# A change to a kernel

A Trainium2 kernel in Tile for eight cores. Each change is traced through the code before it is run; then its result is given, and at the end why.

## The inputs

From the reference program:

~~~python
kernel_name = 'mk_conv_attn_hybrid_d2_conv_nchw512_r4_dbc99f'
~~~

The reference program's inputs, by name, type and shape, before any split over the cores:

~~~text
x: bfloat16 [16, 128, 28, 28]
L0_conv_dw_w: bfloat16 [128, 1, 3, 3]
L0_conv_dw_b: bfloat16 [128]
L0_conv_bn1_g: bfloat16 [128]
L0_conv_bn1_b: bfloat16 [128]
L0_conv_bn1_m: bfloat16 [128]
L0_conv_bn1_v: bfloat16 [128]
L0_conv_pw_w: bfloat16 [128, 128, 1, 1]
L0_conv_pw_b: bfloat16 [128]
L0_conv_bn2_g: bfloat16 [128]
L0_conv_bn2_b: bfloat16 [128]
L0_conv_bn2_m: bfloat16 [128]
L0_conv_bn2_v: bfloat16 [128]
L1_attn_Wq: bfloat16 [128, 128]
L1_attn_Wk: bfloat16 [128, 128]
L1_attn_Wv: bfloat16 [128, 128]
L1_ffn_Wr: bfloat16 [128, 8]
L1_ffn_W1: bfloat16 [8, 128, 512]
L1_ffn_b1: bfloat16 [8, 512]
L1_ffn_W2: bfloat16 [8, 512, 128]
L1_ffn_b2: bfloat16 [8, 128]
~~~

## The kernel

This version passes the check below.

~~~python
from concourse import mybir
DT = mybir.dt
BF = DT.bfloat16
F32 = DT.float32
F16 = DT.float16
ALU = mybir.AluOpType
ACTF = mybir.ActivationFunctionType
AX = mybir.AxisListType
NB = 2
S = 784
H = 392
C = 98
NC = 4
E = 8
O2 = 512 - H
def input_shard_spec():
    return {"x": (("core_a", "core_b", "hbm"), None, None, None)}
def kernel(tc, ins, outs):
    nc = tc.nc
    out = outs[0]
    with (
        tc.sbuf_pool(name="const", bufs=1) as cp,
        tc.sbuf_pool(name="work", bufs=2) as wp,
        tc.sbuf_pool(name="hid", bufs=4) as hp,
        tc.psum_pool(name="ph", bufs=2) as pph,
        tc.psum_pool(name="pf", bufs=3) as ppf,
        tc.psum_pool(name="py", bufs=1) as ppy,
    ):
        nc.scalar.preload_act_table(ACTF.Gelu)
        xs = [cp.tile([128, S], BF, name=f"xb{b}") for b in range(NB)]
        dww = cp.tile([128, 9], BF, name="dww")
        vec = cp.tile([128, 10], BF, name="vec")
        names = ["dw_b", "bn1_g", "bn1_b", "bn1_m", "bn1_v", "pw_b", "bn2_g", "bn2_b", "bn2_m", "bn2_v"]
        pww = cp.tile([128, 128], BF, name="pww")
        wqkv = cp.tile([128, 3, 128], BF, name="wqkv")
        wr = cp.tile([128, E], BF, name="wr")
        w1 = cp.tile([128, E, 512], BF, name="w1")
        w2 = cp.tile([128, E, 512], BF, name="w2")
        b1p = cp.tile([128, 512], BF, name="b1p")
        b2p = cp.tile([128, 128], BF, name="b2p")
        def ldvec(eng, i):
            eng.dma_start(out=vec[:, i : i + 1], in_=ins["L0_conv_" + names[i]][:].unsqueeze(1))
        nc.sync.dma_start(out=xs[0][:], in_=ins["x"][0].rearrange("c h w -> c (h w)"))
        nc.scalar.dma_start(out=dww[:], in_=ins["L0_conv_dw_w"][:].rearrange("c o h w -> c (o h w)"))
        nc.sync.dma_start(out=xs[1][:], in_=ins["x"][1].rearrange("c h w -> c (h w)"))
        for i in (4, 1, 0):
            ldvec(nc.sync, i)
        for i in (3, 2):
            ldvec(nc.scalar, i)
        nc.scalar.dma_start(out=pww[:], in_=ins["L0_conv_pw_w"][:].rearrange("o c h w -> o (c h w)"))
        def eye(name, dt, diag, rest):
            t = cp.tile([128, 128], dt, name=name)
            nc.gpsimd.memset(t[:], rest)
            nc.gpsimd.affine_select(
                out=t[:], in_=t[:], pattern=[[-1, 128]], compare_op=ALU.not_equal, fill=diag, base=0, channel_multiplier=1
            )
            return t
        ident = eye("ident", BF, 1.0, 0.0)
        gm = cp.tile([128, 32, 4], F32, name="gm")
        nc.gpsimd.memset(gm[:], 0.25)
        nc.gpsimd.affine_select(
            out=gm[:], in_=gm[:], pattern=[[-4, 32], [0, 4]], compare_op=ALU.is_ge, fill=0.0, base=0, channel_multiplier=1
        )
        nc.gpsimd.affine_select(
            out=gm[:], in_=gm[:], pattern=[[4, 32], [0, 4]], compare_op=ALU.is_ge, fill=0.0, base=3, channel_multiplier=-1
        )
        mhalf = cp.tile([128, 8], F32, name="mhalf")
        nc.gpsimd.memset(mhalf[:], -0.5)
        phalf = cp.tile([128, 8], F32, name="phalf")
        nc.gpsimd.memset(phalf[:], 0.5)
        for i in (8, 9, 6, 5, 7):
            ldvec(nc.gpsimd, i)
        nc.gpsimd.memset(b1p[:], 0.0)
        nc.gpsimd.memset(b2p[:], 0.0)
        cen = eye("cen", BF, 127.0 / 128.0, -1.0 / 128.0)
        cen16 = eye("cen16", F16, 127.0 / 128.0, -1.0 / 128.0)
        jn = cp.tile([128, 1], BF, name="jn")
        nc.gpsimd.memset(jn[:], 1.0 / 128.0)
        sel = cp.tile([128, E, 128], BF, name="sel")
        nc.gpsimd.memset(sel[:], 0.0)
        nc.gpsimd.affine_select(
            out=sel[:], in_=sel[:], pattern=[[-1, E], [0, 128]], compare_op=ALU.not_equal, fill=1.0 / 128.0, base=0,
            channel_multiplier=1,
        )
        msk = cp.tile([C, 3, 4, C], BF, name="msk")
        nc.gpsimd.memset(msk[:], 1.0)
        for k, q in ((0, 0), (1, 0), (1, 3), (2, 0)):
            nc.gpsimd.affine_select(
                out=msk[:, k, q, :], in_=msk[:, k, q, :], pattern=[[1, C]], compare_op=ALU.is_ge, fill=0.0, base=0,
                channel_multiplier=-1,
            )
        gpads = []
        for u in range(4):
            gp_ = cp.tile([C, NC, 128], BF, name=f"gpad{u}")
            nc.gpsimd.memset(gp_[:], 0.0)
            gpads.append(gp_)
        for i, n in enumerate(["Wq", "Wk", "Wv"]):
            nc.sync.dma_start(out=wqkv[:, i, :], in_=ins["L1_attn_" + n][:, :])
        nc.sync.dma_start(out=b1p[:E, :], in_=ins["L1_ffn_b1"][:, :])
        for q in range(4):
            nc.sync.dma_start(out=w1[:, 2 * q : 2 * q + 2, :], in_=ins["L1_ffn_W1"][2 * q : 2 * q + 2].rearrange("e d h -> d e h"))
        nc.sync.dma_start(out=wr[:], in_=ins["L1_ffn_Wr"][:, :])
        nc.sync.dma_start(out=b2p[:E, :], in_=ins["L1_ffn_b2"][:, :])
        for q in range(4):
            nc.sync.dma_start(
                out=w2[:, 2 * q : 2 * q + 2, :],
                in_=ins["L1_ffn_W2"][2 * q : 2 * q + 2].rearrange("e (p c) d -> p e (c d)", c=4),
            )
        def power(o, i, ex):
            nc.gpsimd.tensor_tensor(o, i, ex[: i.shape[0], : i.shape[1]], op=ALU.pow)
        def halves(ps):
            return [ps[:, O2:512], ps[:, 512 : 512 + H]]
        def hs_(t, h):
            return t[:, h * H : (h + 1) * H]
        dwf = cp.tile([128, 9], F32, name="dwf")
        nc.vector.tensor_copy(dwf[:], dww[:])
        dg = cp.tile([128, 9, 128], BF, name="dg")
        taps = [4, 0, 1, 2, 3, 5, 6, 7, 8]
        for t in taps:
            nc.vector.tensor_scalar(dg[:, t, :], ident[:], dwf[:, t : t + 1], None, op0=ALU.mult)
        nws = cp.tile([128, 1], F32, name="nws")
        nc.vector.tensor_reduce(nws[:], dwf[:], axis=AX.X, op=ALU.add, negate=True)
        vf = cp.tile([128, 10], F32, name="vf")
        sc = cp.tile([128, 2], F32, name="sc")
        bi = cp.tile([128, 2], F32, name="bi")
        def fold_bn(k):
            o = 5 * k
            nc.vector.tensor_copy(vf[:, o : o + 5], vec[:, o : o + 5])
            ve = cp.tile([128, 1], F32, name=f"ve{k}")
            nc.vector.tensor_scalar(ve[:], vf[:, o + 4 : o + 5], 1e-5, None, op0=ALU.add)
            rs = cp.tile([128, 1], F32, name=f"rs{k}")
            power(rs[:], ve[:], mhalf)
            dlt = cp.tile([128, 1], F32, name=f"dl{k}")
            nc.vector.tensor_sub(dlt[:], vf[:, o : o + 1], vf[:, o + 3 : o + 4])
            nc.vector.tensor_mul(sc[:, k : k + 1], rs[:], vf[:, o + 1 : o + 2])
            nc.vector.scalar_tensor_tensor(
                out=bi[:, k : k + 1], in0=dlt[:], scalar=sc[:, k : k + 1], in1=vf[:, o + 2 : o + 3], op0=ALU.mult, op1=ALU.add
            )
        pwt = cp.tile([128, 128], BF, name="pwt")
        wqk = cp.tile([128, 2, 128], BF, name="wqk")
        wv = cp.tile([128, 128], BF, name="wv")
        wrc = cp.tile([128, E], F16, name="wrc")
        w1f = cp.tile([128, E, 512], F16, name="w1f")
        def prep_pw():
            ps = ppf.tile([128, 512], F32, name="f")
            tp = ps[:].bitcast(BF)
            nc.tensor.transpose(tp[:, 0:128], pww[:], ident[:])
            nc.vector.tensor_copy(pwt[:], tp[:, 0:128])
        def prep_qkv():
            ps = ppf.tile([128, 512], F32, name="f")
            tp = ps[:].bitcast(BF)
            for i in range(3):
                nc.tensor.transpose(tp[:, 128 * i : 128 * (i + 1)], wqkv[:, i, :], ident[:])
            nc.vector.tensor_scalar(wqk[:], tp[:, 0:256].rearrange("p (a b) -> p a b", a=2), 4.0, None, op0=ALU.mult)
            nc.vector.tensor_copy(wv[:], tp[:, 256:384])
        def prep_w1(q):
            ps = pph.tile([128, 1024], F32, name="h")
            for k in range(2):
                o = ps[:, 512 * k : 512 * (k + 1)]
                nc.tensor.matmul(o, lhsT=cen[:], rhs=w1[:, 2 * q + k, :], start=True, stop=False)
                nc.tensor.matmul(o, lhsT=sel[:, 2 * q + k, :], rhs=b1p[:], start=False, stop=True)
            o_ = w1f[:, 2 * q : 2 * q + 2, :].rearrange("p a b -> p (a b)")
            if q % 2 == 0:
                nc.scalar.activation(o_, ps[:], ACTF.Identity)
            else:
                nc.vector.tensor_copy(o_, ps[:])
        def prep_wr():
            ps = ppf.tile([128, 512], F32, name="f")
            nc.tensor.matmul(ps[:, 0:E], lhsT=cen[:], rhs=wr[:], start=True, stop=True)
            nc.vector.tensor_copy(wrc[:], ps[:, 0:E])
        xps = [cp.tile([128, S], F16, name=f"xp{b}") for b in range(NB)]
        def stage_a(b):
            xb = xs[b]
            x3 = xb[:].rearrange("p (h w) -> p h w", h=28)
            st = wp.tile([128, 2, 6], F32, name="st")
            for h in range(2):
                nc.vector.bn_stats(st[:, h, :], hs_(xb, h))
            mv = wp.tile([128, 2], F32, name="mv")
            nc.vector.bn_aggr(mv[:], st[:].rearrange("p a b -> p (a b)"))
            nc.vector.scalar_tensor_tensor(
                out=mv[:, 1:2], in0=mv[:, 0:1], scalar=mv[:, 0:1], in1=mv[:, 1:2], op0=ALU.mult, op1=ALU.add
            )
            psc = pph.tile([128, 1024], F32, name="h")
            o3 = [o.rearrange("p (a b) -> p a b", a=14) for o in halves(psc)]
            for hf in range(2):
                for t in taps:
                    dy, dx = divmod(t, 3)
                    r0, r1 = max(14 * hf, 1 - dy), min(14 * hf + 14, 29 - dy)
                    c0, c1 = max(0, 1 - dx), min(28, 29 - dx)
                    nc.tensor.matmul(
                        o3[hf][:, r0 - 14 * hf : r1 - 14 * hf, c0:c1],
                        lhsT=dg[:, t, :],
                        rhs=x3[:, r0 + dy - 1 : r1 + dy - 1, c0 + dx - 1 : c1 + dx - 1],
                        start=(t == 4),
                        stop=False,
                        skip_group_check=True,
                    )
            yield
            psg = ppf.tile([128, 512], F32, name="f")
            nc.tensor.matmul(psg[:, 0:2], lhsT=gm[:].rearrange("p a b -> p (a b)"), rhs=mv[:], start=True, stop=True)
            gs = wp.tile([128, 4], F32, name="gs")
            nc.vector.tensor_copy(gs[:, 0:2], psg[:, 0:2])
            mb = wp.tile([128, 1], BF, name="mb")
            nc.vector.tensor_copy(mb[:], psg[:, 0:1])
            nc.vector.scalar_tensor_tensor(
                out=gs[:, 2:3], in0=gs[:, 0:1], scalar=gs[:, 0:1], in1=gs[:, 1:2], op0=ALU.mult, op1=ALU.subtract
            )
            nc.vector.tensor_scalar(gs[:, 3:4], gs[:, 2:3], -1.0, 1e-5, op0=ALU.mult, op1=ALU.add)
            rstd = wp.tile([128, 1], F32, name="rstd")
            power(rstd[:], gs[:, 3:4], mhalf)
            if b == 0:
                fold_bn(0)
            for hf in range(2):
                todo = []
                r = 0 if hf == 0 else 13
                for dx in range(3):
                    todo.append(((0 if hf == 0 else 6) + dx, o3[hf][:, r, :], 28))
                for side in range(2):
                    cc = 0 if side == 0 else 27
                    for dy in range(3):
                        a, z = 0, 14
                        if hf == 0 and dy == 0:
                            a = 1
                        if hf == 1 and dy == 2:
                            z = 13
                        todo.append((3 * dy + 2 * side, o3[hf][:, a:z, cc], z - a))
                for k, (t, o, n) in enumerate(todo):
                    nc.tensor.matmul(
                        o, lhsT=dg[:, t, :], rhs=mb[:, 0:1].to_broadcast([128, n]), start=False, stop=(k == len(todo) - 1),
                        skip_group_check=True,
                    )
            sb = wp.tile([128, 3], F32, name="sb")
            nc.vector.tensor_mul(sb[:, 0:1], rstd[:], sc[:, 0:1])
            nc.vector.tensor_mul(sb[:, 1:2], gs[:, 0:1], nws[:])
            nc.vector.scalar_tensor_tensor(
                out=sb[:, 2:3], in0=sb[:, 1:2], scalar=sb[:, 0:1], in1=bi[:, 0:1], op0=ALU.mult, op1=ALU.add
            )
            yield
            h1 = wp.tile([128, S], BF, name="h1")
            am = wp.tile([128, 8], F32, name="am")
            for hf, o in enumerate(halves(psc)):
                nc.scalar.activation(hs_(h1, hf), o, ACTF.Relu, bias=sb[:, 2:3], scale=sb[:, 0:1])
                nc.vector.tensor_reduce(am[:, hf : hf + 1], hs_(h1, hf), axis=AX.X, op=ALU.max)
            nc.vector.tensor_scalar(am[:, 2:3], am[:, 0:1], am[:, 1:2], 4.0, op0=ALU.max, op1=ALU.is_ge)
            if b == 0:
                prep_pw()
            pwm = wp.tile([128, 128], BF, name="pwm")
            nc.vector.tensor_scalar(pwm[:], pwt[:], am[:, 2:3], None, op0=ALU.mult)
            yield
            if b == 0:
                fold_bn(1)
            psp = pph.tile([128, 1024], F32, name="h")
            h2 = wp.tile([128, S], F32, name="h2")
            for hf, o in enumerate(halves(psp)):
                nc.tensor.matmul(o, lhsT=pwm[:], rhs=hs_(h1, hf), start=True, stop=True)
                nc.scalar.activation(hs_(h2, hf), o, ACTF.Relu, bias=bi[:, 1:2], scale=sc[:, 1:2])
                nc.vector.tensor_reduce(am[:, 4 + hf : 5 + hf], hs_(h2, hf), axis=AX.X, op=ALU.max)
            nc.vector.tensor_scalar(am[:, 6:7], am[:, 4:5], am[:, 5:6], 0.001, op0=ALU.max, op1=ALU.is_ge)
            yield
            for hf in range(2):
                nc.vector.scalar_tensor_tensor(
                    out=hs_(xps[b], hf), in0=hs_(h2, hf), scalar=am[:, 6:7], in1=hs_(xb, hf), op0=ALU.mult, op1=ALU.add
                )
            yield
        sks = [cp.tile([128, S], BF, name=f"sk{b}") for b in range(NB)]
        svs = [cp.tile([C, 2 * NC, 128], BF, name=f"sv{b}") for b in range(NB)]
        units = {}
        def bcast_rows(ps, col):
            for j in range(NC):
                nc.tensor.matmul(
                    ps[:, j * C : (j + 1) * C], lhsT=col[:, j : j + 1].to_broadcast([C, 128]), rhs=ident[:C, :C],
                    start=True, stop=True,
                )
        def stage_b(b, h):
            u = 2 * b + h
            xp = hs_(xps[b], h)
            sk, sv = sks[b], svs[b]
            f = lambda: ppf.tile([128, 512], F32, name="f")
            ps1 = f()
            nc.tensor.matmul(ps1[:, :H], lhsT=cen16[:], rhs=xp, start=True, stop=True)
            sq = wp.tile([128, H], BF, name="sq")
            nc.scalar.activation(sq[:], ps1[:, :H], ACTF.Square)
            xc = wp.tile([128, H], F16, name="xc")
            nc.vector.tensor_copy(xc[:], ps1[:, :H])
            yield
            ps2 = f()
            for j in range(NC):
                nc.tensor.matmul(ps2[:C, j : j + 1], lhsT=sq[:, j * C : (j + 1) * C], rhs=jn[:], start=True, stop=True)
            sd = wp.tile([C, 3, NC], F32, name="sd")
            nc.vector.tensor_scalar(sd[:, 0, :], ps2[:C, 0:NC], 1e-5, None, op0=ALU.add)
            power(sd[:, 1, :], sd[:, 0, :], phalf)
            stb = wp.tile([C, NC], BF, name="stb")
            nc.vector.tensor_copy(stb[:], sd[:, 1, :])
            nc.vector.tensor_scalar(sd[:, 2, :], sd[:, 1, :], 0.3, None, op0=ALU.mult)
            yield
            ps3 = f()
            bcast_rows(ps3, stb)
            std = wp.tile([128, H], F32, name="std")
            nc.scalar.activation(std[:], ps3[:, :H], ACTF.Identity)
            yield
            sqk = wp.tile([128, H], BF, name="sqk")
            for i, o_ in ((1, hs_(sk, h)), (0, sqk[:])):
                ps = f()
                nc.tensor.matmul(ps[:, :H], lhsT=wqk[:, i, :], rhs=xc[:], start=True, stop=True)
                nc.vector.tensor_tensor(o_, ps[:, :H], std[:], op=ALU.is_ge)
                yield
            psv = f()
            for j in range(NC):
                nc.tensor.matmul(psv[:C, j * 128 : (j + 1) * 128], lhsT=xc[:, j * C : (j + 1) * C], rhs=wv[:], start=True, stop=True)
            nc.vector.tensor_tensor(
                sv[:, NC * h : NC * h + NC, :],
                psv[:C, 0 : NC * 128].rearrange("p (a b) -> p a b", a=NC),
                sd[:, 2, :].unsqueeze(2).to_broadcast([C, NC, 128]),
                op=ALU.is_ge,
            )
            yield
            work = []
            if h == 1:
                mf = wp.tile([C, NC, H], BF, name="mf")
                for j in range(NC):
                    ps = f()
                    nc.tensor.matmul(ps[:C, :H], lhsT=sk[:, j * C : (j + 1) * C], rhs=sqk[:], start=True, stop=True)
                    nc.scalar.activation(mf[:, j, :], ps[:C, :H], ACTF.Sign)
                    work.append((j, 0, NC, mf[:, j, :]))
                    if j % 2:
                        yield
            mt = wp.tile([C, 3, 4, C], BF, name="mt")
            for k, parts in enumerate((((0, 0, 4),), ((1, 0, 3), (3, 3, 1)), ((2, 0, 2),))):
                ps = f()
                n = 0
                for j, p, cnt in parts:
                    nc.tensor.matmul(
                        ps[:C, p * C : (p + cnt) * C],
                        lhsT=sk[:, h * H + j * C : h * H + (j + 1) * C],
                        rhs=sqk[:, j * C : (j + cnt) * C],
                        start=True,
                        stop=True,
                    )
                    work.append((NC * h + j, j, cnt, mt[:, k, p : p + cnt, :].rearrange("p a b -> p (a b)")))
                    n = p + cnt
                nc.vector.scalar_tensor_tensor(
                    out=mt[:, k, :n, :].rearrange("p a b -> p (a b)"),
                    in0=ps[:C, : n * C],
                    scalar=0.1,
                    in1=msk[:, k, :n, :].rearrange("p a b -> p (a b)"),
                    op0=ALU.is_gt,
                    op1=ALU.mult,
                )
            yield
            psa = f()
            for k, (j, i, n, m) in enumerate(work):
                nc.tensor.matmul(
                    psa[:, i * C : (i + n) * C], lhsT=sv[:, j, :], rhs=m, start=(k == 0), stop=(k == len(work) - 1),
                    skip_group_check=True,
                )
            t16 = wp.tile([128, H], F16, name="t16", bufs=3)
            nc.vector.tensor_tensor(t16[:], psa[:, :H], xp, op=ALU.add)
            yield
            ps4 = f()
            nc.tensor.matmul(ps4[:, :H], lhsT=cen16[:], rhs=t16[:], start=True, stop=True)
            sq2 = wp.tile([128, H], BF, name="sq2")
            nc.scalar.activation(sq2[:], ps4[:, :H], ACTF.Square)
            tcs = wp.tile([128, H], F16, name="tcs")
            nc.vector.tensor_copy(tcs[:], ps4[:, :H])
            yield
            ps5 = f()
            for j in range(NC):
                nc.tensor.matmul(ps5[:C, j : j + 1], lhsT=sq2[:, j * C : (j + 1) * C], rhs=jn[:], start=True, stop=True)
            va2 = wp.tile([C, NC], F32, name="va2")
            nc.vector.tensor_scalar(va2[:], ps5[:C, 0:NC], 1e-5, None, op0=ALU.add)
            rs2 = wp.tile([C, NC], BF, name="rs2")
            power(rs2[:], va2[:], mhalf)
            yield
            ps6 = f()
            bcast_rows(ps6, rs2)
            xh = wp.tile([128, H], F16, name="xh")
            nc.vector.tensor_tensor(xh[:], ps6[:, :H], tcs[:], op=ALU.mult)
            xh1 = wp.tile([128, H], F16, name="xh1")
            nc.gpsimd.tensor_scalar(xh1[:], xh[:], 1.0, 1.0, op0=ALU.mult, op1=ALU.add)
            yield
            psl = f()
            for j in range(NC):
                nc.tensor.matmul(psl[:C, j * E : (j + 1) * E], lhsT=xh[:, j * C : (j + 1) * C], rhs=wrc[:], start=True, stop=True)
            L = psl[:C, 0 : NC * E].rearrange("p (a b) -> p a b", a=NC)
            def bc(ap):
                return ap.unsqueeze(2).to_broadcast([C, NC, E])
            m12 = wp.tile([C, 2, NC], F32, name="m12")
            nc.vector.tensor_reduce(m12[:, 0, :], L, axis=AX.X, op=ALU.max)
            e1 = wp.tile([C, NC, E], F32, name="e1")
            nc.vector.tensor_tensor(e1[:], L, bc(m12[:, 0, :]), op=ALU.is_ge)
            l2 = wp.tile([C, NC, E], F32, name="l2")
            nc.vector.scalar_tensor_tensor(out=l2[:], in0=e1[:], scalar=-1e30, in1=L, op0=ALU.mult, op1=ALU.add)
            nc.vector.tensor_reduce(m12[:, 1, :], l2[:], axis=AX.X, op=ALU.max)
            yield
            e2 = wp.tile([C, NC, E], F32, name="e2")
            nc.vector.tensor_tensor(e2[:], l2[:], bc(m12[:, 1, :]), op=ALU.is_ge)
            dd = wp.tile([C, 4, NC], F32, name="dd")
            nc.vector.tensor_sub(dd[:, 0, :], m12[:, 0, :], m12[:, 1, :])
            nc.scalar.activation(dd[:, 1, :], dd[:, 0, :], ACTF.Tanh, scale=0.5)
            nc.vector.tensor_scalar(dd[:, 2, :], dd[:, 1, :], 0.5, 0.5, op0=ALU.mult, op1=ALU.add)
            nc.vector.tensor_scalar(dd[:, 3, :], dd[:, 1, :], -0.5, 0.5, op0=ALU.mult, op1=ALU.add)
            nc.vector.tensor_tensor(e1[:], e1[:], bc(dd[:, 2, :]), op=ALU.mult)
            nc.vector.tensor_tensor(e2[:], e2[:], bc(dd[:, 3, :]), op=ALU.mult)
            g = gpads[u]
            nc.vector.tensor_tensor(g[:, :, :E], e1[:], e2[:], op=ALU.add)
            yield
            pgt = f()
            gtp = pgt[:].bitcast(BF)
            for j in range(NC):
                nc.tensor.transpose(gtp[:, j * C : (j + 1) * C], g[:, j, :], ident[:C, :C])
            gt = wp.tile([128, H], BF, name="gt")
            nc.vector.tensor_copy(gt[:], gtp[:, 0:H])
            scr = nc.dram_tensor(f"gscr{u}", [E, H], BF)
            nc.sync.dma_start(out=scr[:, :], in_=gt[:E, :])
            gb = wp.tile([128, E, H], BF, name="gb")
            nc.sync.dma_start(out=gb[:], in_=scr[:, :].partition_broadcast(128))
            units[u] = (xh1, gt, gb, t16)
            yield
        def stage_c(b, h):
            xh1, gt, gb, t16 = units[2 * b + h]
            py = ppy.tile([128, 512], F32, name="y")
            y = py[:, :H]
            pend = []
            def second(e, cpair, hs):
                hg = hp.tile([128, 2, H], BF, name="hg")
                nc.vector.tensor_tensor(hg[:], hs[:], gb[:, e, :].unsqueeze(1).to_broadcast([128, 2, H]), op=ALU.mult)
                for k in range(2):
                    c = 2 * cpair + k
                    nc.tensor.matmul(
                        y, lhsT=w2[:, e, c * 128 : (c + 1) * 128], rhs=hg[:, k, :], start=(e == 0 and c == 0), stop=False
                    )
            for e in range(E):
                for cpair in range(2):
                    ph = pph.tile([128, 1024], F32, name="h")
                    for k, o in enumerate(halves(ph)):
                        wl = w1f[:, e, :].rearrange("p (h c) -> p c h", c=4)[:, 2 * cpair + k, :]
                        nc.tensor.matmul(o, lhsT=wl, rhs=xh1[:], start=True, stop=True)
                    hs = hp.tile([128, 2, H], BF, name="hs")
                    nc.scalar.activation(hs[:].rearrange("p a b -> p (a b)"), ph[:, O2 : O2 + S], ACTF.Gelu)
                    pend.append((e, cpair, hs))
                    if len(pend) > 2:
                        second(*pend.pop(0))
                    yield
            for p in pend:
                second(*p)
            nc.tensor.matmul(y, lhsT=b2p[:], rhs=gt[:], start=False, stop=True)
            ob = wp.tile([128, H], BF, name="ob")
            nc.vector.tensor_tensor(ob[:], y, t16[:], op=ALU.add)
            every = wp.tile([128, 8, H], BF, name="every")
            with tc.collective(replica_groups=[list(range(8))], shared_outs=[every[:]], sems=1) as cc:
                (recv,) = cc.sems
                cc.remote_dma_broadcast_einops(every[:], ob[:], remote_sem=recv, repeat="R p f -> S p R f")
                cc.wait_inc(recv, 16, acquire=[every[:]])
            nc.sync.dma_start(
                out=out[:].rearrange("(r n) c h w -> n c r (h w)", n=NB)[b][:, :, h * H : (h + 1) * H], in_=every[:]
            )
            yield
        def preps():
            prep_qkv()
            yield
            for q in range(4):
                prep_w1(q)
                yield
            prep_wr()
            yield
        def run(*gens):
            gens = list(gens)
            while gens:
                for g in list(gens):
                    try:
                        next(g)
                    except StopIteration:
                        gens.remove(g)
        def chain(*gens):
            for g in gens:
                yield from g
        def many(g, n):
            while True:
                for _ in range(n):
                    try:
                        next(g)
                    except StopIteration:
                        return
                yield
        run(stage_a(0), stage_a(1), preps())
        run(stage_b(0, 0))
        cs = (lambda: (yield from chain(*(stage_c(b, h) for b in range(NB) for h in range(2)))))()
        bs = chain(stage_b(0, 1), stage_b(1, 0), stage_b(1, 1))
        run(many(bs, 2), cs)
~~~

## The check

Each version is built for the chip and then run in the instruction-level simulator with its race detector on. The run must end, and the outputs must be finite and agree with the reference within bounds. A version can fail by a data race, a semaphore race, a deadlock, NaN or inf, wrong values, a read of memory that it has not written, or a refusal by the build. The simulator fills memory that was never written with NaN and refuses most reads of bytes that still belong to an earlier tile. Tile gives a tile its slot at its first write; tiles of one tag take their slots in the order in which the code first writes them, while other ready work may be reordered; a deadlock over slots is found when the kernel is built.

## Change 1, to the kernel above

~~~diff
--- before.py
+++ after.py
@@ -21,12 +21,11 @@
     with (
         tc.sbuf_pool(name="const", bufs=1) as cp,
         tc.sbuf_pool(name="work", bufs=2) as wp,
-        tc.sbuf_pool(name="hid", bufs=4) as hp,
-        tc.psum_pool(name="ph", bufs=2) as pph,
+        tc.sbuf_pool(name="hid", bufs=8) as hp,
+        tc.psum_pool(name="ph", bufs=4) as pph,
         tc.psum_pool(name="pf", bufs=3) as ppf,
         tc.psum_pool(name="py", bufs=1) as ppy,
     ):
-        nc.scalar.preload_act_table(ACTF.Gelu)
         xs = [cp.tile([128, S], BF, name=f"xb{b}") for b in range(NB)]
         dww = cp.tile([128, 9], BF, name="dww")
         vec = cp.tile([128, 10], BF, name="vec")
@@ -42,82 +41,86 @@
             eng.dma_start(out=vec[:, i : i + 1], in_=ins["L0_conv_" + names[i]][:].unsqueeze(1))
         nc.sync.dma_start(out=xs[0][:], in_=ins["x"][0].rearrange("c h w -> c (h w)"))
         nc.scalar.dma_start(out=dww[:], in_=ins["L0_conv_dw_w"][:].rearrange("c o h w -> c (o h w)"))
-        nc.sync.dma_start(out=xs[1][:], in_=ins["x"][1].rearrange("c h w -> c (h w)"))
+        nc.scalar.preload_act_table(ACTF.Gelu)
         for i in (4, 1, 0):
             ldvec(nc.sync, i)
         for i in (3, 2):
             ldvec(nc.scalar, i)
-        nc.scalar.dma_start(out=pww[:], in_=ins["L0_conv_pw_w"][:].rearrange("o c h w -> o (c h w)"))
-        def eye(name, dt, diag, rest):
-            t = cp.tile([128, 128], dt, name=name)
-            nc.gpsimd.memset(t[:], rest)
-            nc.gpsimd.affine_select(
-                out=t[:], in_=t[:], pattern=[[-1, 128]], compare_op=ALU.not_equal, fill=diag, base=0, channel_multiplier=1
-            )
-            return t
-        ident = eye("ident", BF, 1.0, 0.0)
+        ident = cp.tile([128, 128], BF, name="ident")
+        nc.gpsimd.memset(ident[:], 0.0)
+        nc.gpsimd.affine_select(
+            out=ident[:], in_=ident[:], pattern=[[-1, 128]], compare_op=ALU.not_equal, fill=1.0, base=0, channel_multiplier=1
+        )
+        warm = cp.tile([128, 512], BF, name="warm")
+        nc.vector.memset(warm[:], 0.0)
+        psw = ppy.tile([128, 512], F32, name="y")
+        for k in range(7):
+            nc.tensor.matmul(psw[:], lhsT=warm[:, 0:128], rhs=warm[:], start=True, stop=True)
+        mhalf = cp.tile([128, 8], F32, name="mhalf")
+        nc.vector.memset(mhalf[:], -0.5)
+        phalf = cp.tile([128, 8], F32, name="phalf")
+        nc.vector.memset(phalf[:], 0.5)
         gm = cp.tile([128, 32, 4], F32, name="gm")
-        nc.gpsimd.memset(gm[:], 0.25)
+        nc.vector.memset(gm[:], 0.25)
         nc.gpsimd.affine_select(
             out=gm[:], in_=gm[:], pattern=[[-4, 32], [0, 4]], compare_op=ALU.is_ge, fill=0.0, base=0, channel_multiplier=1
         )
         nc.gpsimd.affine_select(
             out=gm[:], in_=gm[:], pattern=[[4, 32], [0, 4]], compare_op=ALU.is_ge, fill=0.0, base=3, channel_multiplier=-1
         )
-        mhalf = cp.tile([128, 8], F32, name="mhalf")
-        nc.gpsimd.memset(mhalf[:], -0.5)
-        phalf = cp.tile([128, 8], F32, name="phalf")
-        nc.gpsimd.memset(phalf[:], 0.5)
-        for i in (8, 9, 6, 5, 7):
-            ldvec(nc.gpsimd, i)
-        nc.gpsimd.memset(b1p[:], 0.0)
-        nc.gpsimd.memset(b2p[:], 0.0)
-        cen = eye("cen", BF, 127.0 / 128.0, -1.0 / 128.0)
-        cen16 = eye("cen16", F16, 127.0 / 128.0, -1.0 / 128.0)
+        nc.scalar.dma_start(out=pww[:], in_=ins["L0_conv_pw_w"][:].rearrange("o c h w -> o (c h w)"))
+        nc.sync.dma_start(out=xs[1][:], in_=ins["x"][1].rearrange("c h w -> c (h w)"))
+        for i in (9, 6, 5):
+            ldvec(nc.sync, i)
+        for i in (8, 7):
+            ldvec(nc.scalar, i)
+        for i, n in enumerate(["Wq", "Wk", "Wv"]):
+            nc.scalar.dma_start(out=wqkv[:, i, :], in_=ins["L1_attn_" + n][:, :])
+        cen = cp.tile([128, 128], BF, name="cen")
+        cen16 = cp.tile([128, 128], F16, name="cen16")
         jn = cp.tile([128, 1], BF, name="jn")
-        nc.gpsimd.memset(jn[:], 1.0 / 128.0)
-        sel = cp.tile([128, E, 128], BF, name="sel")
-        nc.gpsimd.memset(sel[:], 0.0)
-        nc.gpsimd.affine_select(
-            out=sel[:], in_=sel[:], pattern=[[-1, E], [0, 128]], compare_op=ALU.not_equal, fill=1.0 / 128.0, base=0,
-            channel_multiplier=1,
-        )
         msk = cp.tile([C, 3, 4, C], BF, name="msk")
-        nc.gpsimd.memset(msk[:], 1.0)
-        for k, q in ((0, 0), (1, 0), (1, 3), (2, 0)):
-            nc.gpsimd.affine_select(
-                out=msk[:, k, q, :], in_=msk[:, k, q, :], pattern=[[1, C]], compare_op=ALU.is_ge, fill=0.0, base=0,
-                channel_multiplier=-1,
-            )
-        gpads = []
-        for u in range(4):
-            gp_ = cp.tile([C, NC, 128], BF, name=f"gpad{u}")
-            nc.gpsimd.memset(gp_[:], 0.0)
-            gpads.append(gp_)
-        for i, n in enumerate(["Wq", "Wk", "Wv"]):
-            nc.sync.dma_start(out=wqkv[:, i, :], in_=ins["L1_attn_" + n][:, :])
-        nc.sync.dma_start(out=b1p[:E, :], in_=ins["L1_ffn_b1"][:, :])
-        for q in range(4):
-            nc.sync.dma_start(out=w1[:, 2 * q : 2 * q + 2, :], in_=ins["L1_ffn_W1"][2 * q : 2 * q + 2].rearrange("e d h -> d e h"))
-        nc.sync.dma_start(out=wr[:], in_=ins["L1_ffn_Wr"][:, :])
-        nc.sync.dma_start(out=b2p[:E, :], in_=ins["L1_ffn_b2"][:, :])
-        for q in range(4):
-            nc.sync.dma_start(
-                out=w2[:, 2 * q : 2 * q + 2, :],
-                in_=ins["L1_ffn_W2"][2 * q : 2 * q + 2].rearrange("e (p c) d -> p e (c d)", c=4),
-            )
+        gpads = [cp.tile([C, NC, 128], BF, name=f"gpad{u}") for u in range(4)]
+        def consts():
+            nc.vector.tensor_scalar(cen16[:], ident[:], -1.0 / 128.0, None, op0=ALU.add)
+            nc.vector.tensor_scalar(cen[:], ident[:], -1.0 / 128.0, None, op0=ALU.add)
+            nc.vector.memset(jn[:], 1.0 / 128.0)
+            nc.vector.memset(msk[:], 1.0)
+            for k, q in ((0, 0), (1, 0), (1, 3), (2, 0)):
+                nc.gpsimd.affine_select(
+                    out=msk[:, k, q, :], in_=msk[:, k, q, :], pattern=[[1, C]], compare_op=ALU.is_ge, fill=0.0, base=0,
+                    channel_multiplier=-1,
+                )
+            nc.vector.memset(b1p[:], 0.0)
+            nc.vector.memset(b2p[:], 0.0)
+            for g in gpads:
+                nc.vector.memset(g[:], 0.0)
+        def loads():
+            nc.sync.dma_start(out=b1p[:E, :], in_=ins["L1_ffn_b1"][:, :])
+            for q in range(4):
+                nc.sync.dma_start(
+                    out=w1[:, 2 * q : 2 * q + 2, :], in_=ins["L1_ffn_W1"][2 * q : 2 * q + 2].rearrange("e d h -> d e h")
+                )
+            nc.sync.dma_start(out=wr[:], in_=ins["L1_ffn_Wr"][:, :])
+            nc.sync.dma_start(out=b2p[:E, :], in_=ins["L1_ffn_b2"][:, :])
+            for q in range(4):
+                nc.sync.dma_start(
+                    out=w2[:, 2 * q : 2 * q + 2, :],
+                    in_=ins["L1_ffn_W2"][2 * q : 2 * q + 2].rearrange("e (p c) d -> p e (c d)", c=4),
+                )
         def power(o, i, ex):
             nc.gpsimd.tensor_tensor(o, i, ex[: i.shape[0], : i.shape[1]], op=ALU.pow)
-        def halves(ps):
-            return [ps[:, O2:512], ps[:, 512 : 512 + H]]
         def hs_(t, h):
             return t[:, h * H : (h + 1) * H]
         dwf = cp.tile([128, 9], F32, name="dwf")
         nc.vector.tensor_copy(dwf[:], dww[:])
         dg = cp.tile([128, 9, 128], BF, name="dg")
         taps = [4, 0, 1, 2, 3, 5, 6, 7, 8]
-        for t in taps:
-            nc.vector.tensor_scalar(dg[:, t, :], ident[:], dwf[:, t : t + 1], None, op0=ALU.mult)
+        for k, t in enumerate(taps):
+            if k % 3 == 2:
+                nc.scalar.activation(dg[:, t, :], ident[:], ACTF.Identity, scale=dwf[:, t : t + 1])
+            else:
+                nc.vector.tensor_scalar(dg[:, t, :], ident[:], dwf[:, t : t + 1], None, op0=ALU.mult)
         nws = cp.tile([128, 1], F32, name="nws")
         nc.vector.tensor_reduce(nws[:], dwf[:], axis=AX.X, op=ALU.add, negate=True)
         vf = cp.tile([128, 10], F32, name="vf")
@@ -153,17 +156,16 @@
                 nc.tensor.transpose(tp[:, 128 * i : 128 * (i + 1)], wqkv[:, i, :], ident[:])
             nc.vector.tensor_scalar(wqk[:], tp[:, 0:256].rearrange("p (a b) -> p a b", a=2), 4.0, None, op0=ALU.mult)
             nc.vector.tensor_copy(wv[:], tp[:, 256:384])
-        def prep_w1(q):
-            ps = pph.tile([128, 1024], F32, name="h")
-            for k in range(2):
-                o = ps[:, 512 * k : 512 * (k + 1)]
-                nc.tensor.matmul(o, lhsT=cen[:], rhs=w1[:, 2 * q + k, :], start=True, stop=False)
-                nc.tensor.matmul(o, lhsT=sel[:, 2 * q + k, :], rhs=b1p[:], start=False, stop=True)
-            o_ = w1f[:, 2 * q : 2 * q + 2, :].rearrange("p a b -> p (a b)")
-            if q % 2 == 0:
-                nc.scalar.activation(o_, ps[:], ACTF.Identity)
+        def prep_w1(e):
+            if e == 0:
+                nc.vector.tensor_scalar(b1p[:E, :], b1p[:E, :], 1.0 / 128.0, None, op0=ALU.mult)
+            ps = pph.tile([128, 512], F32, name="h")
+            nc.tensor.matmul(ps[:], lhsT=cen[:], rhs=w1[:, e, :], start=True, stop=False)
+            nc.tensor.matmul(ps[:], lhsT=ident[:, e : e + 1].to_broadcast([128, 128]), rhs=b1p[:], start=False, stop=True)
+            if e % 4 == 3:
+                nc.vector.tensor_copy(w1f[:, e, :], ps[:])
             else:
-                nc.vector.tensor_copy(o_, ps[:])
+                nc.scalar.activation(w1f[:, e, :], ps[:], ACTF.Identity)
         def prep_wr():
             ps = ppf.tile([128, 512], F32, name="f")
             nc.tensor.matmul(ps[:, 0:E], lhsT=cen[:], rhs=wr[:], start=True, stop=True)
@@ -180,8 +182,8 @@
             nc.vector.scalar_tensor_tensor(
                 out=mv[:, 1:2], in0=mv[:, 0:1], scalar=mv[:, 0:1], in1=mv[:, 1:2], op0=ALU.mult, op1=ALU.add
             )
-            psc = pph.tile([128, 1024], F32, name="h")
-            o3 = [o.rearrange("p (a b) -> p a b", a=14) for o in halves(psc)]
+            psc = [pph.tile([128, 512], F32, name="h")[:, :H] for _ in range(2)]
+            o3 = [o.rearrange("p (a b) -> p a b", a=14) for o in psc]
             for hf in range(2):
                 for t in taps:
                     dy, dx = divmod(t, 3)
@@ -238,7 +240,7 @@
             yield
             h1 = wp.tile([128, S], BF, name="h1")
             am = wp.tile([128, 8], F32, name="am")
-            for hf, o in enumerate(halves(psc)):
+            for hf, o in enumerate(psc):
                 nc.scalar.activation(hs_(h1, hf), o, ACTF.Relu, bias=sb[:, 2:3], scale=sb[:, 0:1])
                 nc.vector.tensor_reduce(am[:, hf : hf + 1], hs_(h1, hf), axis=AX.X, op=ALU.max)
             nc.vector.tensor_scalar(am[:, 2:3], am[:, 0:1], am[:, 1:2], 4.0, op0=ALU.max, op1=ALU.is_ge)
@@ -249,9 +251,9 @@
             yield
             if b == 0:
                 fold_bn(1)
-            psp = pph.tile([128, 1024], F32, name="h")
+            psp = [pph.tile([128, 512], F32, name="h")[:, :H] for _ in range(2)]
             h2 = wp.tile([128, S], F32, name="h2")
-            for hf, o in enumerate(halves(psp)):
+            for hf, o in enumerate(psp):
                 nc.tensor.matmul(o, lhsT=pwm[:], rhs=hs_(h1, hf), start=True, stop=True)
                 nc.scalar.activation(hs_(h2, hf), o, ACTF.Relu, bias=bi[:, 1:2], scale=sc[:, 1:2])
                 nc.vector.tensor_reduce(am[:, 4 + hf : 5 + hf], hs_(h2, hf), axis=AX.X, op=ALU.max)
@@ -281,7 +283,7 @@
             sq = wp.tile([128, H], BF, name="sq")
             nc.scalar.activation(sq[:], ps1[:, :H], ACTF.Square)
             xc = wp.tile([128, H], F16, name="xc")
-            nc.vector.tensor_copy(xc[:], ps1[:, :H])
+            nc.scalar.activation(xc[:], ps1[:, :H], ACTF.Identity)
             yield
             ps2 = f()
             for j in range(NC):
@@ -353,7 +355,7 @@
                     psa[:, i * C : (i + n) * C], lhsT=sv[:, j, :], rhs=m, start=(k == 0), stop=(k == len(work) - 1),
                     skip_group_check=True,
                 )
-            t16 = wp.tile([128, H], F16, name="t16", bufs=3)
+            t16 = wp.tile([128, H], F16, name="t16", bufs=4)
             nc.vector.tensor_tensor(t16[:], psa[:, :H], xp, op=ALU.add)
             yield
             ps4 = f()
@@ -361,7 +363,7 @@
             sq2 = wp.tile([128, H], BF, name="sq2")
             nc.scalar.activation(sq2[:], ps4[:, :H], ACTF.Square)
             tcs = wp.tile([128, H], F16, name="tcs")
-            nc.vector.tensor_copy(tcs[:], ps4[:, :H])
+            nc.scalar.activation(tcs[:], ps4[:, :H], ACTF.Identity)
             yield
             ps5 = f()
             for j in range(NC):
@@ -375,7 +377,7 @@
             bcast_rows(ps6, rs2)
             xh = wp.tile([128, H], F16, name="xh")
             nc.vector.tensor_tensor(xh[:], ps6[:, :H], tcs[:], op=ALU.mult)
-            xh1 = wp.tile([128, H], F16, name="xh1")
+            xh1 = wp.tile([128, H], F16, name="xh1", bufs=4)
             nc.gpsimd.tensor_scalar(xh1[:], xh[:], 1.0, 1.0, op0=ALU.mult, op1=ALU.add)
             yield
             psl = f()
@@ -408,22 +410,27 @@
             gtp = pgt[:].bitcast(BF)
             for j in range(NC):
                 nc.tensor.transpose(gtp[:, j * C : (j + 1) * C], g[:, j, :], ident[:C, :C])
-            gt = wp.tile([128, H], BF, name="gt")
+            gt = wp.tile([128, H], BF, name="gt", bufs=4)
             nc.vector.tensor_copy(gt[:], gtp[:, 0:H])
             scr = nc.dram_tensor(f"gscr{u}", [E, H], BF)
             nc.sync.dma_start(out=scr[:, :], in_=gt[:E, :])
-            gb = wp.tile([128, E, H], BF, name="gb")
+            gb = wp.tile([128, E, H], BF, name="gb", bufs=4)
             nc.sync.dma_start(out=gb[:], in_=scr[:, :].partition_broadcast(128))
             units[u] = (xh1, gt, gb, t16)
             yield
-        def stage_c(b, h):
-            xh1, gt, gb, t16 = units[2 * b + h]
+        def stage_c(b, h, lo=0, hi=H):
+            n = hi - lo
+            u = 2 * b + h
+            xh1, gt, gb, t16 = units[u]
             py = ppy.tile([128, 512], F32, name="y")
-            y = py[:, :H]
+            y = py[:, :n]
             pend = []
+            cnt = [0]
             def second(e, cpair, hs):
-                hg = hp.tile([128, 2, H], BF, name="hg")
-                nc.vector.tensor_tensor(hg[:], hs[:], gb[:, e, :].unsqueeze(1).to_broadcast([128, 2, H]), op=ALU.mult)
+                hg = hp.tile([128, 2, n], BF, name=f"hg{n}", bufs=4)
+                eng = nc.gpsimd if cnt[0] % 4 == 3 else nc.vector
+                cnt[0] += 1
+                eng.tensor_tensor(hg[:], hs[:], gb[:, e, lo:hi].unsqueeze(1).to_broadcast([128, 2, n]), op=ALU.mult)
                 for k in range(2):
                     c = 2 * cpair + k
                     nc.tensor.matmul(
@@ -431,59 +438,52 @@
                     )
             for e in range(E):
                 for cpair in range(2):
-                    ph = pph.tile([128, 1024], F32, name="h")
-                    for k, o in enumerate(halves(ph)):
+                    hs = hp.tile([128, 2, n], BF, name=f"hs{n}", bufs=8 if n == H else 4)
+                    if n == H:
+                        ph = [pph.tile([128, 512], F32, name="h")[:, :n] for k in range(2)]
+                    else:
+                        pt = pph.tile([128, 512], F32, name="h")
+                        ph = [pt[:, k * n : (k + 1) * n] for k in range(2)]
+                    for k, o in enumerate(ph):
                         wl = w1f[:, e, :].rearrange("p (h c) -> p c h", c=4)[:, 2 * cpair + k, :]
-                        nc.tensor.matmul(o, lhsT=wl, rhs=xh1[:], start=True, stop=True)
-                    hs = hp.tile([128, 2, H], BF, name="hs")
-                    nc.scalar.activation(hs[:].rearrange("p a b -> p (a b)"), ph[:, O2 : O2 + S], ACTF.Gelu)
+                        nc.tensor.matmul(o, lhsT=wl, rhs=xh1[:, lo:hi], start=True, stop=True)
+                        if n == H:
+                            nc.scalar.activation(hs[:, k, :], o, ACTF.Gelu)
+                    if n != H:
+                        nc.scalar.activation(hs[:].rearrange("p a b -> p (a b)"), pt[:, : 2 * n], ACTF.Gelu)
                     pend.append((e, cpair, hs))
-                    if len(pend) > 2:
+                    if len(pend) > (6 if u == 0 else 2):
                         second(*pend.pop(0))
-                    yield
             for p in pend:
                 second(*p)
-            nc.tensor.matmul(y, lhsT=b2p[:], rhs=gt[:], start=False, stop=True)
-            ob = wp.tile([128, H], BF, name="ob")
-            nc.vector.tensor_tensor(ob[:], y, t16[:], op=ALU.add)
-            every = wp.tile([128, 8, H], BF, name="every")
+            nc.tensor.matmul(y, lhsT=b2p[:], rhs=gt[:, lo:hi], start=False, stop=True)
+            ob = wp.tile([128, n], BF, name=f"ob{n}")
+            nc.vector.tensor_tensor(ob[:], y, t16[:, lo:hi], op=ALU.add)
+            every = wp.tile([128, 8, n], BF, name=f"every{n}")
             with tc.collective(replica_groups=[list(range(8))], shared_outs=[every[:]], sems=1) as cc:
                 (recv,) = cc.sems
                 cc.remote_dma_broadcast_einops(every[:], ob[:], remote_sem=recv, repeat="R p f -> S p R f")
                 cc.wait_inc(recv, 16, acquire=[every[:]])
             nc.sync.dma_start(
-                out=out[:].rearrange("(r n) c h w -> n c r (h w)", n=NB)[b][:, :, h * H : (h + 1) * H], in_=every[:]
-            )
-            yield
-        def preps():
-            prep_qkv()
-            yield
-            for q in range(4):
-                prep_w1(q)
-                yield
-            prep_wr()
-            yield
-        def run(*gens):
-            gens = list(gens)
-            while gens:
-                for g in list(gens):
-                    try:
-                        next(g)
-                    except StopIteration:
-                        gens.remove(g)
-        def chain(*gens):
-            for g in gens:
-                yield from g
-        def many(g, n):
-            while True:
-                for _ in range(n):
-                    try:
-                        next(g)
-                    except StopIteration:
-                        return
-                yield
-        run(stage_a(0), stage_a(1), preps())
+                out=out[:].rearrange("(r n) c h w -> n c r (h w)", n=NB)[b][:, :, h * H + lo : h * H + hi], in_=every[:]
+            )
+        def run(g):
+            for _ in g:
+                pass
+        run(stage_a(0))
+        consts()
+        prep_qkv()
         run(stage_b(0, 0))
-        cs = (lambda: (yield from chain(*(stage_c(b, h) for b in range(NB) for h in range(2)))))()
-        bs = chain(stage_b(0, 1), stage_b(1, 0), stage_b(1, 1))
-        run(many(bs, 2), cs)
+        loads()
+        prep_wr()
+        for e in range(E):
+            prep_w1(e)
+        run(stage_a(1))
+        run(stage_b(0, 1))
+        run(stage_b(1, 0))
+        run(stage_b(1, 1))
+        stage_c(0, 0)
+        stage_c(0, 1)
+        stage_c(1, 0)
+        stage_c(1, 1, 0, H // 2)
+        stage_c(1, 1, H // 2, H)
~~~

### Trace

1. Hunks in order.
- Pools: `hid` bufs 4→8. `ph` goes from 2 two-bank slots to 4 one-bank slots.
- Loads: `preload_act_table`, `xs[1]`, `pww`, `vec` and `wqkv` change queue or place.
- Constants: `warm` and `psw` (tag "y") are added. `sel`, `eye` and `halves` go. Several memsets move to VectorE, and `consts()` and `loads()` defer the rest.
- `dg`: every third tap is written by ScalarE.
- `prep_w1`: one expert per call, with `b1p` scaled in place and an `ident` column as lhsT.
- `stage_a`: `psc` and `psp` become lists of two one-bank tiles.
- `stage_b`: `xc` and `tcs` are written by ScalarE. `t16`, `xh1`, `gt`, `gb` get bufs=4.
- `stage_c`: a plain function over `lo:hi`, with tags `hs{n}`, `hg{n}`, `ob{n}`, `every{n}`. Every fourth gate multiply goes to GpSimd.
- Driver: sequential, with the last unit split into two ranges of 196.

2. PSUM space. `ph` takes 4 × 2 KiB, `pf` 3 and `py` 1, which makes 8 banks out of 8. `psw` uses tag "y" and so shares the slot of `py`. Seven matmuls with `start=True` write it, nobody reads it, and its release depends only on those matmuls. The first `py` write follows on the same PE and overwrites with `start=(e == 0 and c == 0)`. Nothing of the warm-up survives there.

3. SBUF space in rounded figures. Constants are about 52 KiB (`w1`, `w2`, `w1f` at 8192 B each, `gpads` 4096, `svs` 4096). In work, `gb` is 4 × 6272 = 25088, `every392` 2 × 6272 and `every196` 2 × 3136; with the rest the pool is near 90 KiB. In hid, 8 × 1568 + 4 × 1568 + 8 × 784 = 25088 B. The sum is below 170 KiB, against the roughly 208 KiB that the Trainium skill gives on its SBUF page.

4. Are all constants written before the first read in code order? `vec` columns: 4, 1, 0, 3, 2, then 9, 6, 5, 8, 7, so all ten. `fold_bn(0)` and `fold_bn(1)` run within `stage_a(0)`, after those DMAs. `stage_a(0)` needs `ident`, `dg`, `gm`, `mhalf`, `pww`; all are emitted before it. `consts()` precedes `stage_b(0, 0)`, which reads `cen16`, `jn`, `msk` and `gpads`. `phalf` is set early. `prep_qkv()` precedes `stage_b` and `wqkv` is loaded above. `loads()` comes before `prep_wr`, `prep_w1` and `stage_c`. The `b1p` and `b2p` memsets are in `consts()`, before the DMAs into rows 0..7. Tile records these as ordinary write-after-write dependencies.

5. Does `cen` keep its values? `ident` plus −1/128 gives 127/128 on the diagonal and −1/128 elsewhere. Both fit bf16 (127/128 has seven significant bits) and fp16. These are the values `eye` wrote.

6. The bias fold without `sel`. Formerly lhsT row e held 1/128 and `b1p` was raw. Now `ident[:, e : e + 1].to_broadcast([128, 128])` has row e equal to 1 and all else 0, and `b1p[:E, :]` is multiplied by 1/128. Could the scaling happen more than once? It sits under `if e == 0:` and `prep_w1` is called once for each e of 0..7. A power of two is exact in bf16. Row e contributes b1/128 to each of the 128 partitions, as before. The second matmul has `start=False` onto the full bank that the first marked, so it accumulates.

7. `w1f` writes: e = 3 and 7 on VectorE, the others on ScalarE, each to its own `[:, e, :]`. All eight slices are filled before `stage_c`.

8. `stage_a` tiles. Each `psc[hf]` is a bank of its own. Tap 4 is first in `taps` and covers all 14 rows and 28 columns with `start=True`; the later taps and corrections add. The two halves formerly lay either side of a bank border, so the flags act alike. `psc` uses two of the four slots. `psp[0]` and `psp[1]` take the others, written in list order, so no slot is awaited out of order. `stage_a(1)` follows the eight `prep_w1` tiles, each freed by one evacuation.

9. `dg` by ScalarE: `activation(..., ACTF.Identity, scale=dwf[:, t : t + 1])` computes scale × ident with an fp32 [128,1] operand, which the Trainium skill's ScalarE page allows. Taps at k = 2, 5, 8 (t = 1, 5, 8) go there and the rest to VectorE; all nine are covered.

10. Held results of `stage_b`. Four units now run before any `stage_c`. What stays live is `units[u] = (xh1, gt, gb, t16)`. Each of these four tags has four slots, so unit 3 never waits on a `stage_c` read. Did another two-slot tile remain live? `sq`, `xc`, `std`, `sqk`, `mf`, `mt`, `xh`, `tcs` are all consumed inside their unit. `xps`, `sks`, `svs` and `gpads` are constants per image or unit. The `gscr{u}` write and its broadcast read keep their code and order.

11. `pf` tags: within `stage_b` at most `psl` is held across a yield, with `pgt` taken after. Three slots suffice for sequential code.

12. `stage_c` trips, u = 0. Trip 0: `hs` slot 0, two `ph` banks, two matmuls, two Gelu writes into `hs[:, 0, :]` and `hs[:, 1, :]`, pend = 1. At trip 6 pend = 7, so `second` consumes trip 0. At trip 7 the eighth slot is used, and trip 8 reuses slot 0, whose reader was emitted at trip 6. Trip 15 leaves six, which the final loop drains. `hg392` has four slots; the fifth waits only on matmuls emitted earlier. For u = 1, 2 three `hs` live in eight slots. For n = 196, three in four. Every slot wait points backwards, so no cycle.

13. GpSimd multiply: operands are `hs`, `gb` and `hg`, all SBUF and with equal partition sets, so the PSUM ban is met. Does the Pool hazard between Q7 cores apply? Each core reads and writes its own partitions here, and Tile inserts the waits for the matmul. Concurrency with VectorE costs a port lock, not correctness.

14. Bank use at n = 196: `pt[:, 0:196]` and `pt[:, 196:392]` share one bank, each with `start=True`. By the PSUM page of the Trainium skill, the second clears bits and leaves data. Neither half is accumulated further, so both products stand. The Gelu reads `pt[:, :392]` into `hs`'s 2 × 196, with the same layout.

In the n = 392 path the Gelu of `ph[0]` can run while PE writes `ph[1]`: is that a collision? They are separate tiles, hence separate banks.

15. The tail. `y` accumulates 32 matmuls plus `b2p` with `gt[:, lo:hi]`; `ob{n}` adds `t16[:, lo:hi]`. The collective shapes scale with n: `ob` [128, n], `every` [128, 8, n]. `every392` is used three times in two slots, so the third reuses the first slot, whose local reader is the output DMA. Peers may write that slot only once this core has declared it available through `shared_outs=[every[:]]`; the unsplit kernel reused both slots the same way, and the new tag `every196` has a slot for each of its two uses. Each collective has its own `recv` and one wait of 16. Cores run the same sequence, so a GpSimd instruction queued behind a wait blocks no peer's send of that collective.

16. Output columns for (1, 1): 392..588 and 588..784; with the three full units every column is written once. No `yield` remains in `stage_c`, so the plain calls do execute; `stage_a` and `stage_b` are still generators consumed by `run`.

17. Weighing: no fault was followed to a failure. The riskiest access is the reuse of `every392` by the third collective, closed by `shared_outs`, `acquire=[every[:]]` and the local slot release. Next is the four-deep holding of `units`, closed by `bufs=4` on all four tags. The remaining uncertainty is in builder rules for the unread `psw` and the narrower broadcast, on which no printed line speaks. The forecast is a pass.

Verdict before the run: it passes the check (chance of passing: 86 in 100).

### Result

The version read memory that it had not written, or went out of bounds.

~~~text
concourse.bass_interp.WorkerFailure: Worker process crashed during simulation: 1 (exit code 1), 2 (exit code 1), 3 (exit code 1), 4 (exit code 1), 5 (exit code 1), 6 (exit code 1), 7 (exit code 1), 8 (exit code 1)
Worker 1 raised RuntimeError: Attempt to read data for sbuf tensor wrc_192 (id: 39) accessed memory that's uninitialized
(The other workers' errors are in this exception's `raised`, and on stderr.)
~~~

## Trying a fix

Worker 1's message names the SBUF tensor `wrc_192`, id 39, read while uninitialized. Only `prep_wr()` writes `wrc`, and `stage_b` reads it as `rhs=wrc[:]` in the `psl` matmuls. The new driver calls `run(stage_b(0, 0))`, then `loads()`, then `prep_wr()`, so unit 0's read precedes the only write in program order and no dependency makes it wait. Step 4 places `loads()` before `prep_wr` but omits this read. The old driver ran `preps()` first. A repair can put both the load of `wr` and `prep_wr()` before the first `stage_b`, after `consts()` fills `cen`. Moving only `prep_wr()` would read an unloaded `wr`. Moving all of `loads()` would needlessly lose the deferral of the large weights. `w1f` and `w2` are read only in `stage_c`, `wqk` and `wv` are written in time.

~~~diff
--- before.py
+++ after.py
@@ -102,5 +102,4 @@
                     out=w1[:, 2 * q : 2 * q + 2, :], in_=ins["L1_ffn_W1"][2 * q : 2 * q + 2].rearrange("e d h -> d e h")
                 )
-            nc.sync.dma_start(out=wr[:], in_=ins["L1_ffn_Wr"][:, :])
             nc.sync.dma_start(out=b2p[:E, :], in_=ins["L1_ffn_b2"][:, :])
             for q in range(4):
@@ -474,7 +473,8 @@
         consts()
         prep_qkv()
+        nc.sync.dma_start(out=wr[:], in_=ins["L1_ffn_Wr"][:, :])
+        prep_wr()
         run(stage_b(0, 0))
         loads()
-        prep_wr()
         for e in range(E):
             prep_w1(e)
~~~

With `wr` loaded, `cen` set by `consts()` and `prep_wr()` emitted next, `wrc` has a writer before all four reading units, and the dependency orders them. No tile or slot is added; the one `pf` tile is merely taken earlier and freed by its copy. The remaining risk is a later fault that the early stop hid, in the collective tail or the split last unit; its slots and column ranges recount correctly, so a pass is likely. Chance of passing: 88 in 100.

The patched version passed the check.

The pass confirms that `wrc` now has its write before unit 0's read, and that no further fault stops this version in the simulator; the patched version was not run on a chip. The patch cures the fault. It gives up only the deferral of the `wr` load and of `prep_wr()` past unit 0; the large weights stay in `loads()`. Moving `run(stage_b(0, 0))` below `prep_wr()` is another place to mend.

## Why change 1 failed

Tile tracks dependencies from accesses in the order in which they are traced, so a read waits only for writes traced before it; a later write is ordered after it as a write-after-read. The passing kernel drained `preps()` in its first `run`, before any `stage_b`.

By the code, a chip would be harmed too: unit 0 would route on whatever those SBUF bytes held, giving wrong gates (not run).

The trace in hindsight. Step 4 went wrong. It states that "`loads()` comes before `prep_wr`, `prep_w1` and `stage_c`", which is true, but as needs of `stage_b` it names only `cen16`, `jn`, `msk`, `gpads`, `phalf` and what `prep_qkv()` fills. It never asked whether `stage_b` also reads a tile that `loads()` or `prep_wr` fills. The line with `rhs=wrc[:]` stands unchanged in the original kernel, so the diff does not show it. Listing the reads of `stage_b` in order would have met it at the `psl` matmul.

Step 16 looked at the driver only to confirm that the generators execute, not their order. Step 7 compared writer and reader for `w1f` against `stage_c`, and that comparison was not repeated for `wrc`. Step 17 put the remaining uncertainty in `psw` and the broadcast, and so rested on an incomplete list of reads.

Two other steps are loose without affecting the result. Step 11 has `psl` held across a yield, but its last read, the one that writes `l2`, stands before the yield. Step 15 supposes a GpSimd instruction queued behind a wait, but `cc.wait_inc` by default executes nothing and by itself holds no engine.

To carry over. When interleaved generators become sequential calls, list every tile that each call reads, unchanged lines included, and find its writer before the read, in an earlier call or earlier in the same one: Tile makes a reader wait only for writes traced before it.
